# A change to a kernel

A Trainium2 kernel in Tile for eight cores. Each change is traced through the code before it is run; then its result is given, and at the end why.

## The inputs

From the reference program:

~~~python
kernel_name = 'mk_adj_preln_d1_adj_r2_b0ef6a'
_drawn_inputs = setup_float32
def setup_float32(seed: int=0):
    np.random.seed(seed)
    _w = jnp.asarray
    def _rec_inputs():
        import jax
        import jax.numpy as jnp
        _gk = jax.random.key(0)
        x = 7.22e-05 + 1 * jax.random.normal(jax.random.fold_in(_gk, 1), (8, 1024, 512), jnp.float32)
        _a = jax.random.bernoulli(jax.random.fold_in(_gk, 2), 0.0078125, (8, 1024, 1024))
        _a = jnp.logical_or(_a, jnp.swapaxes(_a, -1, -2))
        _a = jnp.logical_or(_a, jnp.eye(1024, dtype=bool))
        _af = _a.astype(jnp.float32)
        _af = _af * jax.random.uniform(jax.random.fold_in(_gk, 3), (8, 1024, 1024), jnp.float32, 0.05, 4.42607)
        adj = _af
        return (x, adj)
    x, adj = _rec_inputs()
    def _L0_gnn_setup():
        import jax, jax.numpy as jnp
        import numpy as np
        NUM_HEADS = 16
        key = jax.random.key(0)
        ks = jax.random.split(key, 7)
        B, N, D = (16, 256, 512)
        return {'x': jax.random.normal(ks[0], (B, N, D), dtype=jnp.float32), 'spatial_encoding': jax.random.normal(ks[1], (B, N, N), dtype=jnp.float32), 'edge_encoding': jax.random.normal(ks[2], (B, N, N), dtype=jnp.float32), 'Wq': jax.random.normal(ks[3], (D, D), dtype=jnp.float32) * D ** (-0.5), 'Wk': jax.random.normal(ks[4], (D, D), dtype=jnp.float32) * D ** (-0.5), 'Wv': jax.random.normal(ks[5], (D, D), dtype=jnp.float32) * D ** (-0.5), 'Wo': jax.random.normal(ks[6], (D, D), dtype=jnp.float32) * D ** (-0.5)}
    _L0_gnn_all = _L0_gnn_setup()
    _L0_gnn_in = {k: v for k, v in _L0_gnn_all.items() if k in ('Wq', 'Wk', 'Wv', 'Wo')}
    del _L0_gnn_all
    return {'x': x, 'adj': adj, 'L0_gnn_Wq': _L0_gnn_in['Wq'], 'L0_gnn_Wk': _L0_gnn_in['Wk'], 'L0_gnn_Wv': _L0_gnn_in['Wv'], 'L0_gnn_Wo': _L0_gnn_in['Wo']}
def setup_float32(seed=0):
    import zlib
    import numpy as np
    out = dict(_drawn_inputs(seed))
    spreads = {}
    factors = {'L0_gnn_Wq': 3.005, 'L0_gnn_Wk': 2.957}
    for name, (base, spread) in spreads.items():
        noise = np.random.default_rng([zlib.crc32(name.encode()), seed]).standard_normal(out[name].shape)
        drawn = base * np.exp(spread * noise) if base else spread * noise
        out[name] = jnp.asarray(drawn.astype(out[name].dtype))
    for name, factor in factors.items():
        out[name] = (out[name] * factor).astype(out[name].dtype)
    return out
def setup_inputs():
    return {k: jnp.asarray(v).astype(jnp.bfloat16) for k, v in setup_float32(0).items()}
~~~

## The kernel

This version passes the check below.

~~~python
from collections import deque
import concourse.bass as bass
import concourse.tile as tile
from concourse import mybir
from concourse.masks import make_identity
BF = mybir.dt.bfloat16
F32 = mybir.dt.float32
ALU = mybir.AluOpType
ACTF = mybir.ActivationFunctionType
def input_shard_spec():
    core = ("core_a", "core_b", "hbm")
    return {"x": (core, None, None), "adj": (core, None, None)}
WIDTHS = [256, 256, 256, 128, 128]
def kernel(tc, ins, outs):
    nc = tc.nc
    out = outs[0]
    x = ins["x"][0]
    adj = ins["adj"][0]
    Wq, Wk, Wv, Wo = (ins["L0_gnn_W" + c] for c in "qkvo")
    SCALE = 512.0 ** -0.5
    groups = [list(range(8))]
    starts = [sum(WIDTHS[:i]) for i in range(len(WIDTHS))]
    NCH = len(WIDTHS)
    with (
        tc.sbuf_pool(name="const", bufs=1) as cp,
        tc.sbuf_pool(name="work", bufs=2) as wp,
        tc.sbuf_pool(name="pbuf", bufs=15) as pp,
        tc.psum_pool(name="ring", bufs=3) as ring,
        tc.psum_pool(name="misc", bufs=2) as misc,
    ):
        nc.scalar.preload_act_table_set("natural_log_exp_and_others")
        x_sb = cp.tile([128, 8, 512], BF, name="x_sb")
        w_sb = {n: cp.tile([128, 4, 512], BF, name="w_" + n) for n in "qkvo"}
        adj_sb = cp.tile([128, 8, 1024], BF, name="adj_sb")
        xr = x.rearrange("(b p) d -> p b d", p=128)
        adjr = adj.rearrange("(b p) m -> p b m", p=128)
        wr = {n: w[:, :].rearrange("(b p) k -> p b k", p=128) for n, w in zip("qkvo", (Wq, Wk, Wv, Wo))}
        nc.sync.dma_start(out=x_sb[:, 0:2, :], in_=xr[:, 0:2, :])
        nc.scalar.dma_start(out=w_sb["k"][:, 0, :], in_=wr["k"][:, 0, :])
        nc.sync.dma_start(out=x_sb[:, 2:4, :], in_=xr[:, 2:4, :])
        nc.scalar.dma_start(out=w_sb["q"][:, 0, :], in_=wr["q"][:, 0, :])
        nc.sync.dma_start(out=adj_sb[:, 0:2, :], in_=adjr[:, 0:2, :])
        nc.sync.dma_start(out=x_sb[:, 4:6, :], in_=xr[:, 4:6, :])
        nc.sync.dma_start(out=x_sb[:, 6:8, :], in_=xr[:, 6:8, :])
        for n in "kq":
            nc.sync.dma_start(out=w_sb[n][:, 1:4, :], in_=wr[n][:, 1:4, :])
        nc.sync.dma_start(out=w_sb["v"][:], in_=wr["v"])
        for c in range(1, 4):
            nc.sync.dma_start(out=adj_sb[:, 2 * c:2 * c + 2, :], in_=adjr[:, 2 * c:2 * c + 2, :])
        nc.sync.dma_start(out=w_sb["o"][:], in_=wr["o"])
        ident = cp.tile([128, 128], BF, name="ident")
        make_identity(nc, ident[:])
        epst = cp.tile([128, 1], F32, name="epst")
        nc.vector.memset(epst[:], 1e-5)
        warm = cp.tile([128, 512], BF, name="warm")
        nc.vector.memset(warm[:], 0.0)
        hT = cp.tile([128, 4, 1024], BF, name="hT")
        wT = {n: cp.tile([128, 4, 4, 128], BF, name="wT_" + n) for n in "qk"}
        wvT = cp.tile([128, 4, 512], BF, name="wvT")
        woT = cp.tile([128, 4, 512], BF, name="woT")
        qT = cp.tile([128, 4, 1024], BF, name="qT")
        kT = cp.tile([128, 4, 1024], BF, name="kT")
        v_sb = cp.tile([128, 8, 16, 33], BF, name="v_sb")
        nc.gpsimd.memset(v_sb[:], 1.0)
        wps = ring.tile([128, 512], F32, name="wps", tag="sc")
        for i in range(10):
            nc.tensor.matmul(wps[:], lhsT=warm[:, 0:128], rhs=warm[:], start=True, stop=True)
        def w_transpose(n, dblk, eng):
            ps = misc.tile([128, 4, 128], BF, name="ps", tag="misc")
            for kb in range(4):
                nc.tensor.transpose(ps[:, kb, :], w_sb[n][:, dblk, kb * 128:(kb + 1) * 128], ident[:])
            eng(wT[n][:, dblk], ps[:])
        def wv_transpose(db):
            ps = misc.tile([128, 4, 128], BF, name="ps", tag="misc")
            for kb in range(4):
                nc.tensor.transpose(ps[:, kb, :], w_sb["v"][:, db, kb * 128:(kb + 1) * 128], ident[:])
            nc.vector.tensor_copy(wvT[:, :, db * 128:(db + 1) * 128], ps[:])
        def wo_transpose(jb):
            ps = misc.tile([128, 4, 128], BF, name="ps", tag="misc")
            for db in range(4):
                nc.tensor.transpose(ps[:, db, :], w_sb["o"][:, jb, db * 128:(db + 1) * 128], ident[:])
            nc.vector.tensor_copy(woT[:, :, jb * 128:(jb + 1) * 128], ps[:])
        E = [None] * NCH
        def make_E(c):
            w = WIDTHS[c]
            e = wp.tile([128, 8, w], BF, name="E", tag="E")
            ps = ring.tile([128, 8, w], BF, name="eps", tag="sc")
            for m in range(8):
                for nb in range(w // 128):
                    nc.tensor.transpose(ps[:, m, nb * 128:(nb + 1) * 128],
                                        adj_sb[:, starts[c] // 128 + nb, m * 128:(m + 1) * 128], ident[:])
            nc.scalar.activation(e[:], ps[:], ACTF.Exp, scale=2.0)
            E[c] = e
        def k_proj(g, c0, w, eng):
            ps = misc.tile([128, w], F32, name="ps", tag="misc")
            for kb in range(4):
                nc.tensor.matmul(ps[:], lhsT=wT["k"][:, g, kb, :], rhs=hT[:, kb, c0:c0 + w],
                                 start=kb == 0, stop=kb == 3)
            eng(kT[:, g, c0:c0 + w], ps[:])
        def q_proj(g, c0, w):
            ps = misc.tile([128, w], F32, name="ps", tag="misc")
            for kb in range(4):
                nc.tensor.matmul(ps[:], lhsT=wT["q"][:, g, kb, :], rhs=hT[:, kb, c0:c0 + w],
                                 start=kb == 0, stop=kb == 3)
            nc.vector.tensor_scalar_mul(qT[:, g, c0:c0 + w], ps[:], SCALE)
        def v_proj(m):
            ps = misc.tile([128, 512], F32, name="ps", tag="misc")
            for kb in range(4):
                nc.tensor.matmul(ps[:], lhsT=hT[:, kb, m * 128:(m + 1) * 128], rhs=wvT[:, kb, :],
                                 start=kb == 0, stop=kb == 3)
            nc.vector.tensor_copy(v_sb[:, m, :, 0:32], ps[:].rearrange("p (h d) -> p h d", d=32))
        def ln_pair(bp):
            st = wp.tile([128, 2, 6], F32, name="st")
            mv = wp.tile([128, 2, 2], F32, name="mv")
            for b in range(2):
                nc.vector.bn_stats(st[:, b, :], x_sb[:, 2 * bp + b, :])
            for b in range(2):
                nc.vector.bn_aggr(mv[:, b, :], st[:, b, :])
            lnv = wp.tile([128, 2], F32, name="lnv")
            nc.scalar.activation(lnv[:], mv[:, :, 1], ACTF.Ln, bias=epst[:])
            rstd = wp.tile([128, 2], F32, name="rstd")
            nc.scalar.activation(rstd[:], lnv[:], ACTF.Exp, scale=-0.5)
            ps = misc.tile([128, 4, 256], BF, name="ps", tag="misc")
            for b in range(2):
                hn = wp.tile([128, 512], BF, name="hn")
                nc.vector.tensor_scalar(hn[:], x_sb[:, 2 * bp + b, :], mv[:, b, 0:1], rstd[:, b:b + 1],
                                        op0=ALU.subtract, op1=ALU.mult)
                for kb in range(4):
                    nc.tensor.transpose(ps[:, kb, b * 128:(b + 1) * 128], hn[:, kb * 128:(kb + 1) * 128], ident[:])
            nc.scalar.activation(hT[:, :, bp * 256:(bp + 1) * 256], ps[:], ACTF.Relu)
        oT = [None] * NCH
        class PV:
            def __init__(self, c, g, P):
                self.c, self.g, self.P, self.first = c, g, P, True
                self.nbk = WIDTHS[c] // 128
                self.mpb = 512 // WIDTHS[c]
            def mm(self, hs, ms):
                if self.first:
                    self.acc = misc.tile([128, 4, self.nbk, 33], F32, name="acc", tag="misc")
                for h in hs:
                    for nb in range(self.nbk):
                        for m in ms:
                            nc.tensor.matmul(self.acc[:, h, nb, :],
                                             lhsT=self.P[m // self.mpb][:, h, m % self.mpb, nb * 128:(nb + 1) * 128],
                                             rhs=v_sb[:, m, 4 * self.g + h, :],
                                             start=self.first, stop=m == 7, skip_group_check=True)
                            self.first = False
            def fin(self):
                c, g, acc, nbk = self.c, self.g, self.acc, self.nbk
                rc = wp.tile([128, 4, nbk, 1], F32, name="rc")
                nc.vector.reciprocal(rc[:], acc[:, :, :, 32:33])
                on = wp.tile([128, nbk, 4, 32], BF, name="on")
                nc.vector.tensor_tensor(on[:].rearrange("p nb h d -> p h nb d"), acc[:, :, :, 0:32],
                                        rc[:].broadcast_to([128, 4, nbk, 32]), op=ALU.mult)
                ps = misc.tile([128, nbk, 128], BF, name="ps", tag="misc")
                for nb in range(nbk):
                    nc.tensor.transpose(ps[:, nb, :], on[:, nb].rearrange("p h d -> p (h d)"), ident[:])
                if g == 0:
                    oT[c] = wp.tile([128, 4, nbk, 128], BF, name="oT", tag="oT")
                nc.vector.tensor_copy(oT[c][:, g], ps[:])
        outps = {}
        def out_mm(c, nb, gs):
            if 0 in gs:
                outps[c, nb] = misc.tile([128, 512], F32, name="ops", tag="misc")
            for g in gs:
                nc.tensor.matmul(outps[c, nb][:], lhsT=oT[c][:, g, nb, :], rhs=woT[:, g, :],
                                 start=g == 0, stop=g == 3)
        mine = {}
        def out_fin(c, nb):
            if nb == 0:
                mine[c] = wp.tile([128, WIDTHS[c] // 128, 512], BF, name="mine", tag="mine")
            nc.vector.tensor_tensor(mine[c][:, nb, :], outps[c, nb][:], x_sb[:, starts[c] // 128 + nb, :], op=ALU.add)
        def send(c):
            nbk = WIDTHS[c] // 128
            ev = wp.tile([128, 8, nbk * 512], BF, name="every", tag="every")
            with tc.collective(replica_groups=groups, shared_outs=[ev[:]], sems=1) as cc:
                inc = cc.remote_dma_broadcast_einops(ev[:], mine[c][:].rearrange("p a b -> p (a b)"),
                                                     remote_sem=cc.sems[0], repeat="R p f -> S p R f")
                cc.wait_inc(cc.sems[0], inc, acquire=[ev[:]])
            for nb in range(nbk):
                n0 = starts[c] + nb * 128
                nc.sync.dma_start(out=out[:, n0:n0 + 128, :].rearrange("r p d -> p r d"),
                                  in_=ev[:].rearrange("p r (a d) -> p r a d", a=nbk)[:, :, nb, :])
        bg = deque()
        done = set()
        def add(cost, fn, tag=None):
            bg.append((cost, fn, tag))
        def run_bg(budget):
            while bg and budget > 0:
                cost, fn, tag = bg.popleft()
                fn()
                done.add(tag)
                budget -= cost
            return budget
        def force(tag):
            while tag not in done:
                cost, fn, t = bg.popleft()
                fn()
                done.add(t)
        def add_out(c):
            for nb in range(WIDTHS[c] // 128):
                add(1.0, lambda nb=nb: (out_mm(c, nb, range(4)), out_fin(c, nb)))
            add(0.0, lambda: send(c))
        def add_pv(pv):
            for h in range(4):
                add(0.22 * pv.nbk, lambda h=h: pv.mm([h], range(8)))
            add(0.3, pv.fin)
            if pv.g == 3:
                add_out(pv.c)
        carry = 0.0
        cpy = nc.vector.tensor_copy
        w_transpose("k", 0, nc.scalar.copy)
        w_transpose("q", 0, nc.scalar.copy)
        for g in range(1, 4):
            add(0.3, lambda g=g: w_transpose("k", g, cpy))
            add(0.3, lambda g=g: w_transpose("q", g, cpy))
            add(1.05, lambda g=g: k_proj(g, 0, 512, cpy))
            add(1.05, lambda g=g: k_proj(g, 512, 512, cpy))
            add(0.5, lambda g=g: q_proj(g, 0, WIDTHS[0]), ("q", 0, g))
            if g == 1:
                for db in range(4):
                    add(0.3, lambda db=db: wv_transpose(db))
            for m in range(3 * (g - 1), min(8, 3 * g)):
                add(1.05, lambda m=m: v_proj(m))
        for jb in range(4):
            add(0.3, lambda jb=jb: wo_transpose(jb))
        for c in range(NCH):
            w = WIDTHS[c]
            mpb = 512 // w
            last_c = c == NCH - 1
            for g in range(4):
                last = last_c and g == 3
                if c + g > 0:
                    force(("q", c, g))
                if g == 1 and not last_c:
                    add(1.0, lambda c=c: make_E(c + 1), ("E", c + 1))
                if g == 2 and not last_c:
                    for gg in range(4):
                        add(0.25 * WIDTHS[c + 1] / 128,
                            lambda c=c, gg=gg: q_proj(gg, starts[c + 1], WIDTHS[c + 1]), ("q", c + 1, gg))
                if g == 0 and c > 0:
                    force(("E", c))
                P = []
                pv = PV(c, g, P)
                if last:
                    while bg:
                        run_bg(100)
                    out_mm(c, 0, [0, 1, 2])
                for mp in range(8 // mpb):
                    if c == 0 and g == 0:
                        ln_pair(mp)
                        k_proj(0, mp * 256, 256, nc.vector.tensor_copy)
                        if mp == 0:
                            q_proj(0, 0, WIDTHS[0])
                            make_E(0)
                    ex = pp.tile([128, 4, mpb, w], BF, name="ex", tag="ex")
                    for hp in range(2):
                        sc = ring.tile([128, 2, mpb, w], F32, name="sc", tag="sc")
                        for mi in range(mpb):
                            m = mpb * mp + mi
                            for hh in range(2):
                                h = 2 * hp + hh
                                nc.tensor.matmul(sc[:, hh, mi, :],
                                                 lhsT=kT[32 * h:32 * h + 32, g, m * 128:(m + 1) * 128],
                                                 rhs=qT[32 * h:32 * h + 32, g, starts[c]:starts[c] + w],
                                                 start=True, stop=True, skip_group_check=True)
                        nc.scalar.activation(ex[:, 2 * hp:2 * hp + 2], sc[:], ACTF.Exp)
                        if last:
                            nc.vector.tensor_tensor(
                                ex[:, 2 * hp:2 * hp + 2], ex[:, 2 * hp:2 * hp + 2],
                                E[c][:, mpb * mp:mpb * (mp + 1), :].unsqueeze(1).broadcast_to([128, 2, mpb, w]),
                                op=ALU.mult)
                    if not last:
                        nc.vector.tensor_tensor(
                            ex[:], ex[:],
                            E[c][:, mpb * mp:mpb * (mp + 1), :].unsqueeze(1).broadcast_to([128, 4, mpb, w]),
                            op=ALU.mult)
                    P.append(ex)
                    if last:
                        pv.mm(range(4), range(mp * mpb, (mp + 1) * mpb))
                    elif c + g > 0 or mp == 3:
                        carry = run_bg(carry + 1.3)
                        carry = min(carry, 0.0)
                if not last:
                    add_pv(pv)
        pv.fin()
        out_mm(NCH - 1, 0, [3])
        out_fin(NCH - 1, 0)
        send(NCH - 1)
~~~

## The check

Each version is built for the chip and then run in the instruction-level simulator with its race detector on. The run must end, and the outputs must be finite and agree with the reference within bounds. A version can fail by a data race, a semaphore race, a deadlock, NaN or inf, wrong values, a read of memory that it has not written, or a refusal by the build. The simulator fills memory that was never written with NaN and refuses most reads of bytes that still belong to an earlier tile. Tile gives a tile its slot at its first write; tiles of one tag take their slots in the order in which the code first writes them, while other ready work may be reordered; a deadlock over slots is found when the kernel is built.

## Change 1, to the kernel above

~~~diff
--- before.py
+++ after.py
@@ -11,6 +11,8 @@
     core = ("core_a", "core_b", "hbm")
     return {"x": (core, None, None), "adj": (core, None, None)}
 WIDTHS = [256, 256, 256, 128, 128]
+SUPER = 3
+BUDGET = 1.25
 def kernel(tc, ins, outs):
     nc = tc.nc
     out = outs[0]
@@ -24,7 +26,10 @@
     with (
         tc.sbuf_pool(name="const", bufs=1) as cp,
         tc.sbuf_pool(name="work", bufs=2) as wp,
-        tc.sbuf_pool(name="pbuf", bufs=15) as pp,
+        tc.sbuf_pool(name="lnp", bufs=3) as lp,
+        tc.sbuf_pool(name="ep", bufs=3) as ep,
+        tc.sbuf_pool(name="op", bufs=3) as op_,
+        tc.sbuf_pool(name="pbuf", bufs=14) as pp,
         tc.psum_pool(name="ring", bufs=3) as ring,
         tc.psum_pool(name="misc", bufs=2) as misc,
     ):
@@ -63,27 +68,28 @@
         v_sb = cp.tile([128, 8, 16, 33], BF, name="v_sb")
         nc.gpsimd.memset(v_sb[:], 1.0)
         wps = ring.tile([128, 512], F32, name="wps", tag="sc")
-        for i in range(10):
+        for i in range(14):
             nc.tensor.matmul(wps[:], lhsT=warm[:, 0:128], rhs=warm[:], start=True, stop=True)
-        def w_transpose(n, dblk, eng):
+        vcopy, acopy = nc.vector.tensor_copy, nc.scalar.copy
+        def transposes(ps, src, n):
+            for i in range(n):
+                nc.tensor.transpose(ps[:, i, :], src(i), ident[:])
+        def w_transpose(n, dblk, eng=vcopy):
             ps = misc.tile([128, 4, 128], BF, name="ps", tag="misc")
-            for kb in range(4):
-                nc.tensor.transpose(ps[:, kb, :], w_sb[n][:, dblk, kb * 128:(kb + 1) * 128], ident[:])
+            transposes(ps, lambda kb: w_sb[n][:, dblk, kb * 128:(kb + 1) * 128], 4)
             eng(wT[n][:, dblk], ps[:])
         def wv_transpose(db):
             ps = misc.tile([128, 4, 128], BF, name="ps", tag="misc")
-            for kb in range(4):
-                nc.tensor.transpose(ps[:, kb, :], w_sb["v"][:, db, kb * 128:(kb + 1) * 128], ident[:])
-            nc.vector.tensor_copy(wvT[:, :, db * 128:(db + 1) * 128], ps[:])
+            transposes(ps, lambda kb: w_sb["v"][:, db, kb * 128:(kb + 1) * 128], 4)
+            vcopy(wvT[:, :, db * 128:(db + 1) * 128], ps[:])
         def wo_transpose(jb):
             ps = misc.tile([128, 4, 128], BF, name="ps", tag="misc")
-            for db in range(4):
-                nc.tensor.transpose(ps[:, db, :], w_sb["o"][:, jb, db * 128:(db + 1) * 128], ident[:])
-            nc.vector.tensor_copy(woT[:, :, jb * 128:(jb + 1) * 128], ps[:])
+            transposes(ps, lambda db: w_sb["o"][:, jb, db * 128:(db + 1) * 128], 4)
+            vcopy(woT[:, :, jb * 128:(jb + 1) * 128], ps[:])
         E = [None] * NCH
         def make_E(c):
             w = WIDTHS[c]
-            e = wp.tile([128, 8, w], BF, name="E", tag="E")
+            e = ep.tile([128, 8, w], BF, name="E", tag="E")
             ps = ring.tile([128, 8, w], BF, name="eps", tag="sc")
             for m in range(8):
                 for nb in range(w // 128):
@@ -91,7 +97,7 @@
                                         adj_sb[:, starts[c] // 128 + nb, m * 128:(m + 1) * 128], ident[:])
             nc.scalar.activation(e[:], ps[:], ACTF.Exp, scale=2.0)
             E[c] = e
-        def k_proj(g, c0, w, eng):
+        def k_proj(g, c0, w, eng=vcopy):
             ps = misc.tile([128, w], F32, name="ps", tag="misc")
             for kb in range(4):
                 nc.tensor.matmul(ps[:], lhsT=wT["k"][:, g, kb, :], rhs=hT[:, kb, c0:c0 + w],
@@ -108,26 +114,31 @@
             for kb in range(4):
                 nc.tensor.matmul(ps[:], lhsT=hT[:, kb, m * 128:(m + 1) * 128], rhs=wvT[:, kb, :],
                                  start=kb == 0, stop=kb == 3)
-            nc.vector.tensor_copy(v_sb[:, m, :, 0:32], ps[:].rearrange("p (h d) -> p h d", d=32))
-        def ln_pair(bp):
-            st = wp.tile([128, 2, 6], F32, name="st")
-            mv = wp.tile([128, 2, 2], F32, name="mv")
+            vcopy(v_sb[:, m, :, 0:32], ps[:].rearrange("p (h d) -> p h d", d=32))
+        mv, rstd = {}, {}
+        def ln_stats(bp):
+            st = lp.tile([128, 2, 6], F32, name="st")
+            mv[bp] = lp.tile([128, 2, 2], F32, name="mv")
             for b in range(2):
                 nc.vector.bn_stats(st[:, b, :], x_sb[:, 2 * bp + b, :])
             for b in range(2):
-                nc.vector.bn_aggr(mv[:, b, :], st[:, b, :])
-            lnv = wp.tile([128, 2], F32, name="lnv")
-            nc.scalar.activation(lnv[:], mv[:, :, 1], ACTF.Ln, bias=epst[:])
-            rstd = wp.tile([128, 2], F32, name="rstd")
-            nc.scalar.activation(rstd[:], lnv[:], ACTF.Exp, scale=-0.5)
-            ps = misc.tile([128, 4, 256], BF, name="ps", tag="misc")
+                nc.vector.bn_aggr(mv[bp][:, b, :], st[:, b, :])
+        def ln_rstd(bp):
+            lnv = lp.tile([128, 2], F32, name="lnv")
+            nc.scalar.activation(lnv[:], mv[bp][:, :, 1], ACTF.Ln, bias=epst[:])
+            rstd[bp] = lp.tile([128, 2], F32, name="rstd")
+            nc.scalar.activation(rstd[bp][:], lnv[:], ACTF.Exp, scale=-0.5)
+        hps = {}
+        def ln_apply(bp):
+            hps[bp] = misc.tile([128, 4, 256], BF, name="ps", tag="misc")
             for b in range(2):
-                hn = wp.tile([128, 512], BF, name="hn")
-                nc.vector.tensor_scalar(hn[:], x_sb[:, 2 * bp + b, :], mv[:, b, 0:1], rstd[:, b:b + 1],
+                hn = lp.tile([128, 512], BF, name="hn")
+                nc.vector.tensor_scalar(hn[:], x_sb[:, 2 * bp + b, :], mv[bp][:, b, 0:1], rstd[bp][:, b:b + 1],
                                         op0=ALU.subtract, op1=ALU.mult)
                 for kb in range(4):
-                    nc.tensor.transpose(ps[:, kb, b * 128:(b + 1) * 128], hn[:, kb * 128:(kb + 1) * 128], ident[:])
-            nc.scalar.activation(hT[:, :, bp * 256:(bp + 1) * 256], ps[:], ACTF.Relu)
+                    nc.tensor.transpose(hps[bp][:, kb, b * 128:(b + 1) * 128], hn[:, kb * 128:(kb + 1) * 128], ident[:])
+        def ln_relu(bp):
+            nc.scalar.activation(hT[:, :, bp * 256:(bp + 1) * 256], hps[bp][:], ACTF.Relu)
         oT = [None] * NCH
         class PV:
             def __init__(self, c, g, P):
@@ -145,27 +156,27 @@
                                              rhs=v_sb[:, m, 4 * self.g + h, :],
                                              start=self.first, stop=m == 7, skip_group_check=True)
                             self.first = False
-            def fin(self):
-                c, g, acc, nbk = self.c, self.g, self.acc, self.nbk
+            def norm(self):
+                nbk, acc = self.nbk, self.acc
                 rc = wp.tile([128, 4, nbk, 1], F32, name="rc")
                 nc.vector.reciprocal(rc[:], acc[:, :, :, 32:33])
-                on = wp.tile([128, nbk, 4, 32], BF, name="on")
-                nc.vector.tensor_tensor(on[:].rearrange("p nb h d -> p h nb d"), acc[:, :, :, 0:32],
+                self.on = wp.tile([128, nbk, 4, 32], BF, name="on")
+                nc.vector.tensor_tensor(self.on[:].rearrange("p nb h d -> p h nb d"), acc[:, :, :, 0:32],
                                         rc[:].broadcast_to([128, 4, nbk, 32]), op=ALU.mult)
+            def fin(self):
+                c, g, nbk = self.c, self.g, self.nbk
                 ps = misc.tile([128, nbk, 128], BF, name="ps", tag="misc")
-                for nb in range(nbk):
-                    nc.tensor.transpose(ps[:, nb, :], on[:, nb].rearrange("p h d -> p (h d)"), ident[:])
-                if g == 0:
-                    oT[c] = wp.tile([128, 4, nbk, 128], BF, name="oT", tag="oT")
-                nc.vector.tensor_copy(oT[c][:, g], ps[:])
-        outps = {}
+                transposes(ps, lambda nb: self.on[:, nb].rearrange("p h d -> p (h d)"), nbk)
+                if oT[c] is None:
+                    oT[c] = op_.tile([128, 4, nbk, 128], BF, name="oT", tag="oT")
+                vcopy(oT[c][:, g], ps[:])
+        outps, mine = {}, {}
         def out_mm(c, nb, gs):
             if 0 in gs:
                 outps[c, nb] = misc.tile([128, 512], F32, name="ops", tag="misc")
             for g in gs:
                 nc.tensor.matmul(outps[c, nb][:], lhsT=oT[c][:, g, nb, :], rhs=woT[:, g, :],
                                  start=g == 0, stop=g == 3)
-        mine = {}
         def out_fin(c, nb):
             if nb == 0:
                 mine[c] = wp.tile([128, WIDTHS[c] // 128, 512], BF, name="mine", tag="mine")
@@ -185,105 +196,165 @@
         done = set()
         def add(cost, fn, tag=None):
             bg.append((cost, fn, tag))
-        def run_bg(budget):
-            while bg and budget > 0:
-                cost, fn, tag = bg.popleft()
-                fn()
-                done.add(tag)
-                budget -= cost
-            return budget
+        def pop():
+            cost, fn, tag = bg.popleft()
+            fn()
+            done.add(tag)
+            return cost
         def force(tag):
             while tag not in done:
-                cost, fn, t = bg.popleft()
-                fn()
-                done.add(t)
-        def add_out(c):
-            for nb in range(WIDTHS[c] // 128):
-                add(1.0, lambda nb=nb: (out_mm(c, nb, range(4)), out_fin(c, nb)))
-            add(0.0, lambda: send(c))
+                pop()
         def add_pv(pv):
-            for h in range(4):
-                add(0.22 * pv.nbk, lambda h=h: pv.mm([h], range(8)))
-            add(0.3, pv.fin)
+            add(0.45 * pv.nbk, lambda: pv.mm([0, 1], range(8)))
+            add(0.45 * pv.nbk, lambda: (pv.mm([2, 3], range(8)), pv.norm()))
+            late.append((pv.c, 0.15 * pv.nbk, pv.fin))
             if pv.g == 3:
-                add_out(pv.c)
+                for nb in range(pv.nbk):
+                    late.append((pv.c, 1.05, lambda nb=nb: (out_mm(pv.c, nb, range(4)), out_fin(pv.c, nb))))
+                late.append((pv.c, 0.0, lambda: send(pv.c)))
+        late = deque()
+        def drain_late():
+            while late:
+                _, cost, fn = late.popleft()
+                add(cost, fn)
+        SW = starts[SUPER]
+        add(0.5, lambda: q_proj(0, WIDTHS[0], SW - WIDTHS[0]), ("q", 0))
+        add(1.1, lambda: make_E(1), ("E", 1))
+        for db in range(4):
+            add(0.3, lambda db=db: wv_transpose(db))
+        def add_quad(g):
+            add(0.3, lambda: w_transpose("k", g))
+            add(0.3, lambda: w_transpose("q", g))
+            add(1.05, lambda: k_proj(g, 0, 512))
+            add(1.05, lambda: k_proj(g, 512, 512))
+            add(1.05, lambda: q_proj(g, 0, 512))
+            if SW > 512:
+                add(0.5, lambda: q_proj(g, 512, SW - 512))
+            add(0, lambda: None, ("q", g))
+        for m in range(8):
+            add(1.05, lambda m=m: v_proj(m))
+        for c in range(2, SUPER):
+            add(1.1, lambda c=c: make_E(c), ("E", c))
+        add_quad(1)
+        def finish_mult(item):
+            if item is None:
+                return
+            ex, c, mp, mpb, w = item
+            nc.vector.tensor_tensor(
+                ex[:], ex[:],
+                E[c][:, mpb * mp:mpb * (mp + 1), :].unsqueeze(1).broadcast_to([128, 4, mpb, w]),
+                op=ALU.mult)
+        units = [(c, g) for g in range(4) for c in range(SUPER)]
+        units += [(c, g) for c in range(SUPER, NCH) for g in range(4)]
         carry = 0.0
-        cpy = nc.vector.tensor_copy
-        w_transpose("k", 0, nc.scalar.copy)
-        w_transpose("q", 0, nc.scalar.copy)
-        for g in range(1, 4):
-            add(0.3, lambda g=g: w_transpose("k", g, cpy))
-            add(0.3, lambda g=g: w_transpose("q", g, cpy))
-            add(1.05, lambda g=g: k_proj(g, 0, 512, cpy))
-            add(1.05, lambda g=g: k_proj(g, 512, 512, cpy))
-            add(0.5, lambda g=g: q_proj(g, 0, WIDTHS[0]), ("q", 0, g))
-            if g == 1:
-                for db in range(4):
-                    add(0.3, lambda db=db: wv_transpose(db))
-            for m in range(3 * (g - 1), min(8, 3 * g)):
-                add(1.05, lambda m=m: v_proj(m))
-        for jb in range(4):
-            add(0.3, lambda jb=jb: wo_transpose(jb))
-        for c in range(NCH):
-            w = WIDTHS[c]
-            mpb = 512 // w
-            last_c = c == NCH - 1
-            for g in range(4):
-                last = last_c and g == 3
-                if c + g > 0:
-                    force(("q", c, g))
-                if g == 1 and not last_c:
-                    add(1.0, lambda c=c: make_E(c + 1), ("E", c + 1))
-                if g == 2 and not last_c:
+        pend = None
+        pend_pv = []
+        with tc.manual_schedule(engines={mybir.EngineType.PE, mybir.EngineType.Activation, mybir.EngineType.DVE}):
+            ln_stats(0)
+            ln_rstd(0)
+            w_transpose("k", 0, acopy)
+            w_transpose("q", 0, acopy)
+            ln_stats(1)
+            ln_apply(0)
+            ln_rstd(1)
+            ln_relu(0)
+            make_E(0)
+            ln_stats(2)
+            ln_apply(1)
+            k_proj(0, 0, 256)
+            q_proj(0, 0, WIDTHS[0])
+            ln_rstd(2)
+            ln_relu(1)
+            for u, (c, g) in enumerate(units):
+                w = WIDTHS[c]
+                mpb = 512 // w
+                nsteps = 8 // mpb
+                last = u == len(units) - 1
+                if u > 0:
+                    force(("q", g) if c < SUPER else ("q", c, g))
+                    force(("E", c)) if c > 0 else None
+                if (c, g) == (0, 1):
+                    add_quad(2)
+                if (c, g) == (0, 2):
+                    add_quad(3)
+                if (c, g) == (0, 3):
+                    for jb in range(4):
+                        add(0.3, lambda jb=jb: wo_transpose(jb))
+                nxt = SUPER if (c, g) == (min(1, SUPER - 1), 3) else (c + 1 if c >= SUPER and g == 1 else None)
+                if nxt is not None and nxt < NCH:
+                    add(0.55 * WIDTHS[nxt] / 128, lambda n=nxt: make_E(n), ("E", nxt))
                     for gg in range(4):
-                        add(0.25 * WIDTHS[c + 1] / 128,
-                            lambda c=c, gg=gg: q_proj(gg, starts[c + 1], WIDTHS[c + 1]), ("q", c + 1, gg))
-                if g == 0 and c > 0:
-                    force(("E", c))
+                        add(0.27 * WIDTHS[nxt] / 128,
+                            lambda n=nxt, gg=gg: q_proj(gg, starts[n], WIDTHS[n]), ("q", nxt, gg))
                 P = []
                 pv = PV(c, g, P)
-                if last:
-                    while bg:
-                        run_bg(100)
-                    out_mm(c, 0, [0, 1, 2])
-                for mp in range(8 // mpb):
-                    if c == 0 and g == 0:
-                        ln_pair(mp)
-                        k_proj(0, mp * 256, 256, nc.vector.tensor_copy)
-                        if mp == 0:
-                            q_proj(0, 0, WIDTHS[0])
-                            make_E(0)
+                for mp in range(nsteps):
+                    if u == 0:
+                        if mp < 3:
+                            if mp == 0:
+                                ln_stats(3)
+                        if 1 <= mp:
+                            k_proj(0, mp * 256, 256, vcopy)
+                    if last and mp == 0:
+                        finish_mult(pend)
+                        pend = None
+                        drain_late()
+                        while pend_pv:
+                            add_pv(pend_pv.pop(0))
+                        while bg:
+                            pop()
+                        drain_late()
+                        while bg:
+                            pop()
+                        out_mm(c, 0, [0, 1, 2])
                     ex = pp.tile([128, 4, mpb, w], BF, name="ex", tag="ex")
+                    scs = [ring.tile([128, 2, mpb, w], F32, name="sc", tag="sc") for _ in range(2)]
+                    for mi in range(mpb):
+                        m = mpb * mp + mi
+                        for h in range(4):
+                            nc.tensor.matmul(scs[h // 2][:, h % 2, mi, :],
+                                             lhsT=kT[32 * h:32 * h + 32, g, m * 128:(m + 1) * 128],
+                                             rhs=qT[32 * h:32 * h + 32, g, starts[c]:starts[c] + w],
+                                             start=True, stop=True, skip_group_check=True)
                     for hp in range(2):
-                        sc = ring.tile([128, 2, mpb, w], F32, name="sc", tag="sc")
-                        for mi in range(mpb):
-                            m = mpb * mp + mi
-                            for hh in range(2):
-                                h = 2 * hp + hh
-                                nc.tensor.matmul(sc[:, hh, mi, :],
-                                                 lhsT=kT[32 * h:32 * h + 32, g, m * 128:(m + 1) * 128],
-                                                 rhs=qT[32 * h:32 * h + 32, g, starts[c]:starts[c] + w],
-                                                 start=True, stop=True, skip_group_check=True)
-                        nc.scalar.activation(ex[:, 2 * hp:2 * hp + 2], sc[:], ACTF.Exp)
+                        nc.scalar.activation(ex[:, 2 * hp:2 * hp + 2], scs[hp][:], ACTF.Exp)
                         if last:
                             nc.vector.tensor_tensor(
                                 ex[:, 2 * hp:2 * hp + 2], ex[:, 2 * hp:2 * hp + 2],
                                 E[c][:, mpb * mp:mpb * (mp + 1), :].unsqueeze(1).broadcast_to([128, 2, mpb, w]),
                                 op=ALU.mult)
-                    if not last:
-                        nc.vector.tensor_tensor(
-                            ex[:], ex[:],
-                            E[c][:, mpb * mp:mpb * (mp + 1), :].unsqueeze(1).broadcast_to([128, 4, mpb, w]),
-                            op=ALU.mult)
                     P.append(ex)
+                    if u == 0 and mp < 3:
+                        if mp < 2:
+                            ln_apply(mp + 2)
+                            if mp == 0:
+                                ln_rstd(3)
+                            ln_relu(mp + 2)
                     if last:
                         pv.mm(range(4), range(mp * mpb, (mp + 1) * mpb))
-                    elif c + g > 0 or mp == 3:
-                        carry = run_bg(carry + 1.3)
-                        carry = min(carry, 0.0)
+                        continue
+                    if u == 0 and mp < 3:
+                        finish_mult(pend)
+                        pend = (ex, c, mp, mpb, w)
+                        continue
+                    carry = max(carry + BUDGET, 0.0)
+                    first = True
+                    while bg and carry > 0.25:
+                        carry -= pop()
+                        if first:
+                            finish_mult(pend)
+                            pend = None
+                            first = False
+                    finish_mult(pend)
+                    pend = (ex, c, mp, mpb, w)
+                    carry = min(carry, 0.5)
+                    drain_late()
+                    if pend_pv:
+                        add_pv(pend_pv.pop(0))
                 if not last:
-                    add_pv(pv)
-        pv.fin()
-        out_mm(NCH - 1, 0, [3])
-        out_fin(NCH - 1, 0)
-        send(NCH - 1)
+                    pend_pv.append(pv)
+            pv.norm()
+            pv.fin()
+            out_mm(NCH - 1, 0, [3])
+            out_fin(NCH - 1, 0)
+            send(NCH - 1)
~~~

### Trace

1. The hunks in order.
 - Constants `SUPER = 3` and `BUDGET = 1.25`.
 - Pools: `lnp`, `ep`, `op` with 3 buffers each; `pbuf` goes from 15 to 14.
 - Warm matmuls 10 to 14, still on `wps`; a `transposes` helper.
 - `make_E` allocates from `ep`. `ln_pair` is split into `ln_stats`, `ln_rstd`, `ln_apply`, `ln_relu`.
 - `PV.fin` is split into `norm` and `fin`; `oT` moves to `op_`.
 - Queue: `pop`, `force`, `late`, and PV in two items.
 - Units run g-major for chunks 0 to 2, then chunks 3 and 4.
 - `manual_schedule` on PE, Activation and DVE; the E multiply is deferred through `pend`.

2. Space, in bytes per partition. Const: x 8192, four weights 16384, adj 16384, ident 256, epst 32, warm 1024, hT 8192, wT 8192, wvT and woT 8192, qT and kT 16384, v_sb 8448, total 91680. Work: (32+512+2048+16384)*2 = 37952. lnp: (64+32+32+32+1024)*3 = 3552. ep: 4096*3 = 12288. op: 2048*3 = 6144. pbuf: 4096*14 = 57344. The sum is 208960 against about 208 KiB (as the Trainium skill's SBUF page counts it), so about 3,900 remain. PSUM: ring 3 slots of 4096 bytes is 6 banks, misc 2 banks, 8 in all. `q_proj(0, 256, 512)` is 2048 bytes, exactly one bank. It fits.

3. Prologue with engine order fixed. Misc tiles in order: wT k, wT q, hps0, hps1, kproj0, qproj0, hps2, kproj1, hps3, kproj2, kproj3. Can `q_proj(0, 0, 256)` block? If it takes hps1's slot, it waits for `ln_relu(1)`, which ACT issues after E0's exp and `ln_rstd(2)`. Those need PE transposes already issued and `ln_stats(2)`, earlier on DVE. None needs `q_proj`. hps3 after hps2 needs `ln_relu(2)`, which needs only transposes issued before it. kproj3 after hps3 needs `ln_relu(3)`, likewise issued already. No cycle.

4. Layer-norm tiles. Four `mv` and `rstd` on 3 slots: `ln_stats(3)` reuses mv[0], whose last reader `ln_apply(0)` is earlier on DVE. `rstd[3]` reuses rstd[0], read by the same call. The fourth `hn` waits for the first one's transposes, already in PE order. hT columns: `k_proj(0, mp*256, 256)` at mp 1, 2, 3 follows relu 1, 2, 3. The first full-width read, `q_proj(0,256,512)`, is popped at mp 3, when all of hT is written.

5. Queue at the start: q0, E1, four wv, eight v_proj, E2, quad 1. Unit 0 mp 3: carry 1.25 pops q0 and E1. Unit 1 pops wv0 to wv2, then wv3 and v0, then v1, then v2 and v3. Unit 2 does `force(("E", 2))`, popping v4 to v7 and E2. Unit 2's steps pop quad 1 up to its last q_proj; unit 3's force takes the tag. Every forced tag is in the queue: ("q",2) is added at (0,1), ("q",3) at (0,2), ("q",3,g) and ("E",3) at (1,3), and chunk 4's at (3,1). No empty `popleft`.

6. Can the ex slots lock? The 15th ex needs the first one free, at unit 3 step 2. In unit 3 step 0, carry 1.25 pops PV0a (0.9) and PV0b (0.9), both before that exp in PE order. PV1b is popped at unit 3 step 2, and its slots are wanted only from ex 19 (unit 4 step 2). PV2's slots are wanted from ex 23 (unit 5 step 2), and its halves pop at unit 4 steps 2 and 3. From unit 7 the queue empties. Units 10 and 11 carry about 5.8 and 4.2 against 5.0 of budget, and chunk 3 units use two ex each, so the backlog stays below the 14 slots.

7. Is a PV read ahead of its E multiply? `pend` for a unit's last step is finished in the next unit's first step, either after the first pop or at the plain `finish_mult(pend)`. Only afterwards does `add_pv(pend_pv.pop(0))` queue that PV. For u == 0, mp 1 and 2 finish ex0 and ex1, and mp 3 finishes ex2. Closed.

8. Three E slots: E3 reuses E0's. At unit 10 the queue is empty when E3 is added, so `make_E(3)` is the first pop, ahead of the `finish_mult` still reading E[0] for (0,3) mp 3. On ACT the E3 exp waits for that DVE multiply. The multiply needs only exps earlier on ACT, and nothing between them on DVE needs E3. The release covers every accessor, so no early overwrite; and since the multiply and what is ahead of it on DVE do not need E3, no cycle among per-engine streams. E4 reuses E1's after unit 10's last multiply, long past.

9. `norm` and `fin`. `late` is drained before `add_pv`, so fin k enters the queue after PV k's halves and before PV k+1; `on` has two slots and at most one waits. acc is held only between adjacent queue items. `start=self.first` fires once per acc, and the later heads overwrite cleared bits in disjoint columns, which is the Trainium skill's PSUM idiom of one `first_mm` per bank.

10. Score matmuls now interleave four heads in `scs[h // 2][:, h % 2, mi, :]`. Does any bank see two row tiles? The h % 2 step is mpb*w*4 = 2048 bytes, so h 0 to 3 write four different banks; the second mi returns each row tile to its own bank. Slot reuse is separated by the exp. No collision.

11. Output side. wo transposes enter at (0,3), ahead of chunk 0's output. Three oT slots hold chunks 0 to 2; oT[3] is written after chunk 0's outputs in FIFO order. Sends go 0, 1, 2, 3, 4 identically on every core. mine and every keep two slots; a third waits on an earlier transfer, which does not need later work.

12. Last unit: pend is finished, both drains empty late and bg, so oT[4] holds groups 0 to 2 before `out_mm(c, 0, [0, 1, 2])`. outps and acc take both misc slots; `norm` frees acc before `fin`'s transpose tile. Group 3 completes the sum.

13. No fault was found. The riskiest access is E3's write over E0 with a reader traced later, closed by the release covering `finish_mult(pend)` and by independent DVE progress. The remaining exposure is a slot deadlock under the fixed order. The forecast is a pass.

Verdict before the run: it passes the check (chance of passing: 77 in 100).

### Result

The version passed the check.

## Why change 1 passed

A near version read memory that it had not written, or went out of bounds:

~~~text
concourse.bass_interp.WorkerFailure: Worker process crashed during simulation: 1 (exit code 1), 2 (exit code 1), 4 (exit code 1), 5 (exit code 1), 6 (exit code 1), 7 (exit code 1), 8 (exit code 1)
Worker 1 raised RuntimeError: Attempt to read data for sbuf tensor oT_2758 (id: 159) accessed memory that's potentially conflicting with
- oT_851 (line 171, id: 71)
(The other workers' errors are in this exception's `raised`, and on stderr.)
~~~

From that version to this one:

~~~diff
--- before.py
+++ after.py
@@ -300,4 +300,6 @@
                         pend = None
                         drain_late()
+                        while pend_pv:
+                            add_pv(pend_pv.pop(0))
                         while bg:
                             pop()
~~~

The change could most easily have broken at the hand-over to the last unit. It delays each PV. A unit ends with `pend_pv.append(pv)`, and the PV enters `bg` only at the tail of a step in the next unit. The last unit, (4, 3), never reaches that tail because it takes `continue`. At its start `pend_pv` still holds the PV of (4, 2), while `out_mm(c, 0, [0, 1, 2])` is about to read group 2 of `oT[4]`. The loop `while pend_pv: add_pv(pend_pv.pop(0))` queues that PV. `while bg` then runs its halves and `norm`, and the second `drain_late()` with its `while bg` runs `fin`, which writes `oT[c][:, g]`.

The near version differs only by that loop. It never writes group 2 of `oT[4]`, although groups 0 and 1 claimed the slot. Its message reports a read of `oT_2758` that conflicts with `oT_851`. These are likely `oT[4]` and `oT[1]`: on three slots the fifth tile reuses the second's, and the unwritten bytes still belong to the earlier tile. The rule comes from the check: most reads need bytes written under the reading tile. What the chip would return there is not run.

The trace in hindsight. The forecast was right. Step 12 covered the deciding place but left out the deciding line. It derives that "oT[4] holds groups 0 to 2" from "both drains empty late and bg", yet those drains alone would leave group 2 unwritten, as the near version shows. The `pend_pv` loop supplies the missing PV, and the trace never quotes it. The recount gives 208960 bytes and about 3,900 spare, and the pops of steps 5 and 6 agree with the costs. The pass settles the slot-deadlock doubt of step 13 for the build. Its choice of E3's write as the riskiest access missed the real one.

To carry over. When a change delays work through several staging lists, count at the last iteration what each list still holds, and name the line that flushes each one before the final consumer reads.
